# A change to a kernel

A Trainium2 kernel in raw Bass. Each change is traced through the code before it is run; then its result is given, and at the end why.

## The inputs

From the reference program:

~~~python
kernel_name = 'mk_seq_postln_d1_jaxref_r4_d74a36'
~~~

The reference program's inputs, by name, type and shape:

~~~text
L0_attn_x: float32 [4, 2048, 256]
L0_attn_W1q: float32 [256, 256]
L0_attn_b1q: float32 [256]
L0_attn_W2q: float32 [256, 256]
L0_attn_b2q: float32 [256]
L0_attn_W1k: float32 [256, 256]
L0_attn_b1k: float32 [256]
L0_attn_W2k: float32 [256, 256]
L0_attn_b2k: float32 [256]
L0_attn_W1v: float32 [256, 256]
L0_attn_b1v: float32 [256]
L0_attn_W2v: float32 [256, 256]
L0_attn_b2v: float32 [256]
L0_attn_ln_w: float32 [256]
L0_attn_ln_b: float32 [256]
L0_ffn_ln_gamma: float32 [256]
L0_ffn_ln_beta: float32 [256]
L0_ffn_mu: float32 [256, 16, 16]
L0_ffn_scale: float32 [1]
L0_ffn_w1: float32 [16, 256, 64]
L0_ffn_b1: float32 [16, 64]
L0_ffn_w2: float32 [16, 64, 256]
L0_ffn_b2: float32 [16, 256]
~~~

## The kernel

This version passes the check below. Parts that the changes do not touch are left out, as marked.

~~~python
from contextlib import ExitStack
import concourse.bass as bass
from concourse import mybir
F32 = mybir.dt.float32
F32R = mybir.dt.float32r
ALU = mybir.AluOpType
ACT = mybir.ActivationFunctionType
P = 128
GT = 4
LN_EPS = 1e-5
NORM_EPS = 1e-12
BANK = 512
QUAD, FOUR = 32, 4
def build(nc, x, xT, W1q, b1q, W2qT_b, W1k, b1k, W2kT_b, W1v, b1v, W2v, b2v, ln_w, ln_b,
          gamma, beta, mu, scale, w1, b1, w2, b2, out):
    B, T, D = x.shape
# ... lines 17 to 19 left out
    KB = D // P
    SB = ES // P
    TILES = B * T // P
    GROUPS = TILES // GT
    GB = GROUPS // B
# ... lines 25 to 30 left out
    out_t = out.rearrange("b (t p) d -> p (b t) d", p=P)
    top = ExitStack()
    with top:
# ... lines 34 to 38 left out
        with nc.sbuf_tensor("ET_hi", [P, GROUPS, SB * GT, P], F32R) as place:
            ET_hi = place
        x1_all = sb("x1_all", [P, TILES, D])
# ... lines 42 to 50 left out
        xn = [xn_all[:, q * GT * (D + 1):(q + 1) * GT * (D + 1)].rearrange("p (t d) -> p t d", t=GT)
# ... lines 52 to 86 left out
        PAIRS = E // 2
# ... lines 88 to 106 left out
        def pair_statistics(dve, a, r):
            take_statistics(dve, a, r)
            take_deviation(dve, a, r)
# ... lines 110 to 112 left out
        def take_deviation(dve, a, r):
            dve.wait_ge(o_stats, 2 * a + r + 1)
            nc.vector.tensor_scalar(ve_o[:, 2 * r:2 * r + 2],
                                    st_o[:, r, :].rearrange("p (t s) -> p t s", s=3)[:, :, 2],
                                    1.0 / D, LN_EPS * SCORE_DIV2, ALU.mult, ALU.add).then_inc(o_ve, 1)
        def weight_out(a, c):
            mean = st_o[:, c // 2, 3 * (c % 2) + 1:3 * (c % 2) + 2]
            nc.vector.scalar_tensor_tensor(out=out_tile(c), in0=out_tile(c), scalar=mean, in1=lnw_rows[:, :],
                                           op0=ALU.subtract, op1=ALU.mult).then_inc(o_weighted, 1)
        def add_out(dve, a, c):
# ... lines 123 to 127 left out
            nc.vector.scalar_tensor_tensor(out=z, in0=out_tile(c), scalar=rs_o[:, c:c + 1], in1=z,
                                           op0=ALU.mult, op1=ALU.add).then_inc(z_ready, 1)
# ... lines 130 to 135 left out
        def invert_o(pool, a, r):
            pool.wait_ge(o_ve, 2 * a + r + 1)
            pair = slice(2 * r, 2 * r + 2)
            pool.tensor_tensor(rs_o[:, pair], ve_o[:, pair], minus_half[:, pair], ALU.pow).then_inc(o_rs, 1)
        def pair_moments(st):
            return st.rearrange("p r (t s) -> p (r t) s", s=3)
        def z_deviation(dve, a, p):
# ... lines 143 to 145 left out
            nc.vector.tensor_scalar(ve_z[:, p, :], pair_moments(st_z[:, p, :, :])[:, :, 2], 1.0 / D, LN_EPS,
                                    ALU.mult, ALU.add).then_inc(z_ve, 1)
# ... lines 148 to 152 left out
        def apply_z(act, a, p, tiles):
            act.wait_ge(z_shift, a + 1)
            for t in tiles:
                xt = x1_all[:, bass.ds(GT * a + t, 1), :].rearrange("p o d -> p (o d)")
                nc.scalar.activation(xt, xt, ACT.Identity, scale=r_z[:, p, t:t + 1],
                                     bias=nm_z[:, p, t:t + 1]).then_inc(x1_ready, 1)
# ... lines 159 to 161 left out
        def invert_x1(pool, a, p):
            pool.wait_ge(z_rs, a + 1)
            pool.tensor_tensor(vinv[:, :], r_z[:, p, :], r_z[:, p, :], ALU.mult).then_inc(z_vinv, 1)
            pool.wait_ge(z_vinv, a + 1)
            pool.tensor_tensor(var_x1[:, :], var_z[:, p, :], vinv[:, :], ALU.mult).then_inc(x1_var, 1)
            pool.wait_ge(x1_var, a + 1)
            pool.tensor_tensor(ve_x1[:, :], var_x1[:, :], eps_cols[:, :], ALU.add).then_inc(x1_ve, 1)
# ... lines 169 to 171 left out
        def scale_tokens(k, q):
            for t in range(GT):
                tile = GT * k + t
                nc.vector.scalar_tensor_tensor(
                    out=xn[q][:, t, 0:D], in0=x1_all[:, bass.ds(tile, 1), :].rearrange("p o d -> p (o d)"),
                    scalar=r2_all[:, bass.ds(tile, 1)], in1=g_rows[:, :],
                    op0=ALU.mult, op1=ALU.mult).then_inc(tok_scaled, 1)
        def add_beta(engine, k, q):
            if k == 1:
                engine.wait_ge(tok_weighted, 1)
            else:
                engine.wait_ge(tok_scaled, GT if k == 0 else GT * k)
            engine.tensor_tensor(xn[q][:, :, 0:D], xn[q][:, :, 0:D],
                               b_rows[:, :].unsqueeze(1).to_broadcast([P, GT, D]), ALU.add).then_inc(xn_ready, 1)
# ... lines 186 to 191 left out
        def floor_norms(dve, k, q):
            dve.wait_ge(n2_ready, GT * k + GT + 1)
            nc.vector.tensor_scalar(n2_low[:, q, :], n2[:, q, :], NORM_EPS ** 2, None, ALU.max
                                    ).then_inc(n2_floored, 1)
# ... lines 196 to 198 left out
        def turn_xn(pe, k, q):
# ... lines 200 to 202 left out
            for kb in range(KB):
                for t in range(GT):
                    last = nc.tensor.transpose(xnT_ps[kb][:, t * P:(t + 1) * P],
                                               xn[q][:, t, kb * P:(kb + 1) * P], ident[:, :])
            last.then_inc(xnT_done, 1)
        def round_xnT(act, k, q):
# ... lines 209 to 216 stand in the diff
        with ExitStack() as attn:
            def asb(name, shape, dt=F32):
                return sb(name, shape, dt, attn)
# ... lines 220 to 222 left out
            staged = x1_all[:, TILES - 16:TILES, :].rearrange("p t d -> p (t d)")
# ... lines 224 to 347 left out
            K_SLOT, V_SLOT = 0, 3
# ... lines 349 to 352 left out
            tail_hi = [state_hi, h_hi[:, K_SLOT, :, 0:D], h_hi[:, K_SLOT, :, D:2 * D], h_hi[:, V_SLOT, :, 0:D]]
            tail_lo = [state_lo, h_lo[:, K_SLOT, :, 0:D], h_lo[:, K_SLOT, :, D:2 * D], h_lo[:, V_SLOT, :, 0:D]]
# ... lines 355 to 417 left out
            def _(pool):
# ... lines 419 to 436 left out
                def add_ln_b(g, pairs=range(2)):
# ... lines 438 to 440 left out
                    for r in pairs:
                        xp = x1_all[:, bass.ds(g * GT + 2 * r, 2), :]
                        pool.tensor_tensor(xp, xp, lnb_rows[:, :].unsqueeze(1).to_broadcast([P, 2, D]),
                                           ALU.add).then_inc(xb_ready, 1)
# ... lines 445 to 448 left out
                def split_ktok(g, m):
                    pool.wait_ge(ktok_rounded, 2 * g + m + 1)
                    pair = slice(2 * m, 2 * m + 2)
                    pool.tensor_tensor(ktok_lo[:, pair, :], k_tok[:, pair, 0:D], ktok_hi[:, pair, :].bitcast(F32),
                                       ALU.subtract).then_inc(ktok_split, 1)
                def split_v(g, m):
                    pool.wait_ge(v_rounded, 2 * g + m + 1)
                    pair = slice(2 * m, 2 * m + 2)
                    pool.tensor_tensor(v_lo[:, pair, :], v_tok[:, pair, :], v_hi[:, pair, :].bitcast(F32),
                                       ALU.subtract).then_inc(v_split, 1)
                def split_vsum(g, m):
                    pool.wait_ge(vsum_rounded, 2 * g + m + 1)
                    pair = slice(2 * m, 2 * m + 2)
# ... lines 462 to 466 left out
                def scale_mu():
                    pool.wait_ge(mu_copied, 1)
                    pool.tensor_tensor(mu_unit[:, :, :], mu_in[:, :, :],
                                       mu_rows_sb.unsqueeze(1).to_broadcast([P, KB, ES]), ALU.mult
# ... lines 471 to 475 left out
                def weight_tokens(q):
                    pool.wait_ge(tok_divided, GT)
                    pool.tensor_tensor(xn[q][:, :, 0:D], xn[q][:, :, 0:D],
                                       g_rows[:, :].unsqueeze(1).to_broadcast([P, GT, D]), ALU.mult
                                       ).then_inc(tok_weighted, 1)
# ... lines 481 to 488 stand in the diff
                        split_vsum(a, 0)
                    if attend and settle:
                        invert_z(pool, a - 1, j % 2)
                        invert_x1(pool, a - 1, j % 2)
                    if attend and not settle:
# ... lines 494 to 498 left out
                    if attend and settle:
# ... lines 500 to 530 left out
            def _(act):
# ... lines 532 to 535 left out
                def bias(n, m):
# ... lines 537 to 546 left out
                def hidden(g, j, n, m):
# ... lines 548 to 552 left out
                    nc.scalar.activation(exact, ps, ACT.Gelu, bias=bias(n, m)).then_inc(h_rounded, 1)
# ... lines 554 to 557 left out
                def round_ktok(g):
# ... lines 559 to 561 left out
                    for m in range(2):
                        pair = slice(2 * m, 2 * m + 2)
                        nc.scalar.copy(ktok_hi[:, pair, :], k_tok[:, pair, 0:D]).then_inc(ktok_rounded, 1)
                def round_vsum(g, m):
                    act.wait_ge(v_summed, GT * g + 2 * m + 1)
                    pair = slice(2 * m, 2 * m + 2)
                    nc.scalar.copy(vsum_hi[:, pair, :], v_sum[:, pair, :]).then_inc(vsum_rounded, 1)
                def round_v(g, m):
                    act.wait_ge(v_biased, 2 * g + m + 1)
                    pair = slice(2 * m, 2 * m + 2)
                    nc.scalar.copy(v_hi[:, pair, :], v_tok[:, pair, :]).then_inc(v_rounded, 1)
# ... lines 573 to 576 left out
                def round_state(ba, i, to=state_hi):
                    act.wait_ge(state_updated, CB * ba + i)
                    nc.scalar.copy(to[:, :, :], state_halves).then_inc(state_rounded, 1)
                def divide_tokens(k, q, tiles):
# ... lines 581 to 583 left out
                    for t in tiles:
                        tile = GT * k + t
                        nc.scalar.activation(xn[q][:, t, 0:D], x1_all[:, tile, :], ACT.Copy,
                                             scale=r2_all[:, tile:tile + 1]).then_inc(tok_divided, 1)
# ... lines 588 to 592 left out
                def mu_factors():
                    act.wait_ge(mu_rs, 1)
                    nc.scalar.activation(mu_fac[:, :], mu_inv[:, :], ACT.Copy, scale=scale_col[:, :]).then_inc(mu_scaled, 1)
                    act.wait_ge(mu_scaled, 1)
                    for sblk in range(SB):
                        nc.scalar.activation(mu_diag[:, sblk, :], ident[:, :], ACT.Copy,
                                             scale=mu_fac[:, sblk:sblk + 1]).then_inc(mu_spread, 1)
# ... lines 600 to 609 left out
                def body(g, j, ba, attend=True, project=True, settle=True, more=True):
# ... lines 611 to 629 left out
                    def follow(c):
                        i = GT * ja + c
                        if i + 1 < TB:
                            round_state(ba, i + 1)
# ... lines 634 to 637 left out
                    if attend and not settle:
                        mu_factors()
                        copy_mu_rows()
                    if attend:
                        round_masked(a)
# ... lines 643 to 650 stand in the diff
                    if attend:
                        round_vsum(a, 1)
                    hidden(g, j, WV1, 0)
                    if attend:
                        follow(1)
# ... lines 656 to 660 left out
                    if attend:
                        follow(2)
                        if settle and more:
# ... lines 664 to 683 left out
            def _(pe):
# ... lines 685 to 771 left out
                def scores(a, chunks):
                    if chunks[0] == 0:
                        if not (isinstance(a, int) and a == 0):
                            pe.wait_ge(masked_split, a)
                        pe.wait_ge(h_rounded, 6 * a + 4)
                    for c in chunks:
                        if c % 2 == 0:
                            pe.wait_ge(kT_moved[c // 2], 16 * FOUR * a + 16 * FOUR)
                        toks = slice(c * P, (c + 1) * P)
                        for kb in range(KB):
                            last = nc.tensor.matmul(scores_ps[:, toks], kT[:, c // 2, kb, c % 2, :], hq[:, kb, toks],
                                                    start=(kb == 0), stop=(kb == KB - 1))
                    if chunks[-1] == GT - 1:
                        last.then_inc(scores_done, 1)
                def read_state(ba, i, c, p, start, stop, hi=state_hi, lo=state_lo):
                    pe.wait_ge(state_split, CB * ba + i)
                    if c == 0:
                        pe.wait_ge(hkq_split, 4 * (GB * ba + i // GT) + 4)
                    toks = slice(c * P, (c + 1) * P)
                    for kb in range(KB):
                        last = split3(out_tile(c), (h_hi[:, p, kb, toks], h_lo[:, p, kb, toks]),
                                      (hi[:, kb, :], lo[:, kb, :]), start and kb == 0, stop and kb == KB - 1, shared=True)
                    return last
# ... lines 795 to 811 left out
                def carry(a, c, start):
                    pe.wait_ge(vsum_split, 2 * a + c // 2 + 1)
                    if isinstance(a, int) and a == 0 and c == 1:
                        pe.wait_ge(ones_rounded, 1)
                    nc.tensor.matmul(out_tile(c), ones_r[:, :], vsum_hi[:, c, :], start=start, stop=False,
                                     skip_group_check=True)
                    nc.tensor.matmul(out_tile(c), ones_r[:, :], vsum_lo[:, c, :], start=False, stop=False,
                                     skip_group_check=True)
                def chunk(a, ja, ba, c, p, updated=False):
# ... lines 821 to 831 left out
                    else:
                        attend_chunk(a, c, True, False)
                        carry(a, c, False)
                        last = read_state(ba, i, c, p, False, True)
# ... lines 836 to 838 left out
                def last_chunks(a, ja, ba, p):
                    i = GT * ja
                    def update(c):
                        pe.wait_ge(state_split, CB * ba + i + c)
                        update_state(a, c, False)
# ... lines 844 to 852 stand in the diff
                    scores(a, (0, 1))
                    update(0)
                    scores(a, (2, 3))
# ... lines 856 to 890 left out
                def body(g, j, ba, attend=True, project=True, settle=True, more=True):
# ... lines 892 to 904 left out
                    if opening:
                        scores(a, (0, 1))
                    elif attend:
                        scores(a, range(GT))
                    if not attend:
# ... lines 910 to 917 stand in the diff
                    if opening:
                        update_state(a, 0, True)
                    elif attend:
                        chunk(a, ja, ba, 0, p)
                    hidden(g, j, WV1, 0)
                    if opening:
                        chunk(a, ja, ba, 0, p, updated=True)
                    if attend:
                        chunk(a, ja, ba, 1, p)
# ... lines 927 to 945 left out
            def _(dve):
# ... lines 947 to 952 left out
                def bias(n, m):
# ... lines 954 to 972 left out
                def spread_b2k():
                    dve.wait_ge(fold_loaded, 16 * 2)
                    for kb in range(KB):
                        nc.vector.tensor_scalar(b2k_wide[:, kb, :], ones[:, :], w2k_in[:, kb, D:D + 1], None,
                                                ALU.mult).then_inc(b2k_spread, 1)
# ... lines 978 to 996 left out
                def bias_v(g, j, m):
# ... lines 998 to 1000 left out
                    nc.vector.tensor_tensor(v_tok[:, 2 * m:2 * m + 2, :],
                                            job_bank(j, V2[m])[:, :].rearrange("p (t d) -> p t d", t=2),
                                            b2v_rows[:, :].unsqueeze(1).to_broadcast([P, 2, D]),
                                            ALU.add).then_inc(v_biased, 1)
# ... lines 1005 to 1018 left out
                def close_sum(g, j):
                    if j < GB - 1:
                        dve.wait_ge(v_summed, GT * g + GT - 1)
                        dve.wait_ge(vsum_split, 2 * g + 1)
                        nc.vector.scalar_tensor_tensor(out=v_sum[:, 0, :], in0=v_tok[:, GT - 1, :],
                                                       scalar=k_tok[:, GT - 1, D:D + 1], in1=v_sum[:, GT - 1, :],
                                                       op0=ALU.mult, op1=ALU.add).then_inc(v_summed, 1)
# ... lines 1026 to 1036 left out
                def split_state(ba, i, hi=state_hi, lo=state_lo):
                    dve.wait_ge(state_rounded, CB * ba + i)
# ... lines 1039 to 1044 left out
                def exponent_shift():
                    dve.wait_ge(moe_loaded, 16 * 6)
                    nc.vector.tensor_scalar(shift[:, :], scale_col[:, :], -1.0, None, ALU.mult).then_inc(scale_neg, 1)
                    dve.wait_ge(scale_neg, 1)
                    nc.vector.tensor_tensor(shift[:, :], shift[:, :], scale_col[:, :], ALU.min).then_inc(shift_ready, 1)
                def body(g, j, ba, attend=True, project=True, settle=True, more=True):
                    a, ja = g - 1, (j - 1) % GB
                    p = ja % 2
                    def follow(c):
                        i = GT * ja + c + 1
                        if i < TB:
                            split_state(ba, i)
# ... lines 1057 to 1063 left out
                        split_masked(a)
                    if attend:
                        sum_v(a, ja, 1)
# ... lines 1067 to 1077 stand in the diff
                        exponent_shift()
                    if attend:
                        if settle:
                            shift_z(dve, a - 1, 1 - p)
                        pair_statistics(dve, a, 0)
                        follow(1)
# ... lines 1084 to 1123 left out
                        z_statistics(a, p, 1)
                        z_deviation(dve, a, p)
                def last_body(a, ba):
# ... lines 1127 to 1132 stand in the diff
                    tail_state(2)
                    sum_v(a, ja, 2)
# ... lines 1135 to 1143 stand in the diff
                split_first_x()
                dve.wait_ge(masks_ready, 1)
                spread_b2k()
# ... lines 1147 to 1151 left out
                body(1, 1, 0, settle=False)
                with dve.Fori(0, B - 1) as b:
# ... lines 1154 to 1166 left out
        with ExitStack() as moe:
            def msb(name, shape, dt=F32):
                return sb(name, shape, dt, moe)
            def msem(name):
                return sem(name, moe)
            with nc.sbuf_tensor("ET_lo", [P, GROUPS, SB * GT, P], F32R) as place:
# ... lines 1173 to 1175 left out
            rinv = msb("rinv", [P, TILES])
            blank = msb("blank", [P, 12])
            with nc.sbuf_tensor("x1_over_xnT", [P, 2, GT, D], F32) as place:
# ... lines 1179 to 1183 left out
            SPLIT = (1, 2, 3)
            FIRST = GB * SPLIT[0]
            SPLIT_GROUPS = range(FIRST, GB * SPLIT[-1] + GB)
            AGAIN = 2 * GB
            x1_spill = nc.dram_tensor("x1_spill", [len(SPLIT_GROUPS), P, GT, D], F32, kind="Internal").ap()
            x1_again = [e_turn[0][:, :, :, :, :].rearrange("p f s t c -> p (f s t c)"),
# ... lines 1190 to 1193 left out
            x1_again = {FIRST + n: place.rearrange("p (t d) -> p t d", d=D) for n, place in enumerate(x1_again)}
            x1_spilled = [msem(f"x1_spilled{i}") for i in range(2)]
            x1_reloaded = [msem(f"x1_reloaded{i}") for i in range(2)]
            e_rounded = msem("e_rounded")
            e_split = msem("e_split")
            so_split = msem("so_split")
# ... lines 1200 to 1205 left out
            with nc.sbuf_tensor("so_hi", [P, B, SB, D], F32R) as place:
                so_hi = place
            w1_sb = msb("w1_sb", [P, KB, E, H])
            w1_loaded = msem("w1_loaded")
            w2_loaded = msem("w2_loaded")
            ones_set = msem("ones_set")
            logits_done = msem("logits_done")
            e_ready = msem("e_ready")
            e_turned = msem("e_turned")
            e_moved = [msem(f"e_moved{i}") for i in range(2)]
            tile_folded = msem("tile_folded")
            half_folded = msem("half_folded")
            rinv_ready = msem("rinv_ready")
            colinv_ready = msem("colinv_ready")
            slot_in_ready = msem("slot_in_ready")
            slot_in_turned = msem("slot_in_turned")
            slot_inT_ready = msem("slot_inT_ready")
# ... lines 1223 to 1230 left out
            hs_blank = [hs.rearrange("p r (b e s) -> p r b e s", b=B, e=2)[w * H:(w + 1) * H, :, :, 1 - w, :]
                        for w in range(2)]
            hs_blanked = msem("hs_blanked")
# ... lines 1234 to 1236 left out
            hs_done = msem("hs_done")
            hs_biased = msem("hs_biased")
            hs_ready = msem("hs_ready")
            soT_done = msem("soT_done")
            soT_ready = msem("soT_ready")
# ... lines 1242 to 1248 stand in the diff
            nm_y = msb("nm_y", [P, 2, GT])
            mixed = msem("mixed")
            y_summed = msem("y_summed")
            mix_scaled = msem("mix_scaled")
            y_added = msem("y_added")
            y_stats = msem("y_stats")
            y_ve = msem("y_ve")
            y_rs = msem("y_rs")
            y_shift = msem("y_shift")
            y_normed = msem("y_normed")
            stored = [msem(f"stored{q}") for q in range(GB)]
            mix_ps = [bank[0:4], bank[4:8]]
# ... lines 1261 to 1266 stand in the diff
                for kb in range(KB):
                    sp.dma_start(w1_sb[:, kb, :, :], w1[:, kb * P:(kb + 1) * P, :].rearrange("e p h -> p e h")
                                 ).then_inc(w1_loaded, 16)
                def exchange_e(g):
                    sp.wait_ge(e_turned, GT * g + 2 * GT)
                    for j in range(FOUR):
                        quad = slice(QUAD * j, QUAD * j + QUAD)
# ... lines 1274 to 1276 left out
                def spill_x1(g):
# ... lines 1278 to 1281 left out
                    sp.dma_start(x1_spill[n], x1_all[:, GT * g:GT * g + GT, :]).then_inc(x1_spilled[n % 2], 16)
                def reload_x1(g):
# ... lines 1284 to 1294 left out
                    sp.dma_start(x1_again[g], x1_spill[n]).then_inc(x1_reloaded[n % 2], 16)
                for g in range(GROUPS):
                    if g + GB - 1 in SPLIT_GROUPS:
# ... lines 1298 to 1304 left out
                for g in range(FIRST, AGAIN):
                    reload_x1(g)
                for k in range(LAST):
# ... lines 1308 to 1319 stand in the diff
                                                  (slot_inT_ready, SB))):
                    pool.memset(blank[:, n:n + 1], 0.0).then_inc(starts, at)
                for q in range(GB):
                    pool.memset(xn[q][:, :, D:D + 1], 1.0).then_inc(ones_set, 1)
                def split_e(g):
                    pool.wait_ge(e_rounded, g - FIRST + 1)
                    exact = ET_all[:, g, :, :]
                    pool.tensor_tensor(ET_lo[:, g, :, :], exact, ET_hi[:, g, :, :].bitcast(F32), ALU.subtract
                                       ).then_inc(e_split, 1)
                def route(b, last):
                    for q in range(GB):
# ... lines 1331 to 1339 left out
                        if b == 0 and q == 0:
                            xp = x1_all[:, GT * (GROUPS - 1) + 2:GT * GROUPS, :]
                            pool.tensor_tensor(xp, xp, lnb_rows[:, :].unsqueeze(1).to_broadcast([P, 2, D]),
                                               ALU.add).then_inc(xb_ready, 1)
# ... lines 1344 to 1353 left out
                for b in range(1, B - 1):
                    route(b, last=False)
                route(B - 1, last=True)
# ... lines 1357 to 1360 left out
                    pool.memset(hs_blank[w], 0.0).then_inc(hs_blanked, 1)
                pool.wait_ge(hs_blanked, 2)
                for g in range(GROUPS - GB + 1, GROUPS):
# ... lines 1364 to 1381 stand in the diff
                    tiles = slice(2 * pair, 2 * pair + 2)
# ... lines 1383 to 1390 stand in the diff
            def _(act):
                def exps(b, t):
                    q = t // GT % GB
# ... lines 1394 to 1396 left out
                    nc.scalar.activation(e_tok[:, t % 4, :], log_ps[t % 2][:, 0:ES], ACT.Exp, bias=shift[:, :],
                                         scale=xinv[:, q, t % GT:t % GT + 1],
# ... lines 1399 to 1441 left out
                route(B - 1, last=True)
                for half in range(2):
# ... lines 1444 to 1446 left out
                    pairs = slice(half * PAIRS // 2, (half + 1) * PAIRS // 2)
                    nc.scalar.activation(hs[:, pairs, :], hs[:, pairs, :], ACT.Gelu).then_inc(hs_ready, 1)
                round_e(GROUPS - 1)
                for n in range(4):
                    act.wait_ge(so_done, n + 1)
                    nc.scalar.copy(so_hi[:, n, :, :] if n in SPLIT else so[:, n, :, :], so_ps[n][:, :].rearrange("p (s d) -> p s d", s=SB)
# ... lines 1453 to 1467 stand in the diff
                for k in range(LAST):
                    scale_mix(k)
# ... lines 1470 to 1482 stand in the diff
                def logits(b, t):
                    q = t // GT % GB
                    toks = slice((t % GT) * P, (t % GT + 1) * P)
                    if t % GT == 0:
# ... lines 1487 to 1536 left out
                for r in range(PAIRS):
                    pe.wait_ge(slot_inT_ready, SB * B + 1 + r // 4)
# ... lines 1539 to 1555 left out
                for n in range(B):
                    pe.wait_ge(soT_ready, 3 * B + n + 1)
# ... lines 1558 to 1565 left out
                for k in range(GROUPS):
                    for t in range(GT):
                        if k == 0:
                            pe.wait_ge(so_ready, t + 1)
                        if k > 1 and t < SUMMED:
                            pe.wait_ge(y_summed, SUMMED * (k - 2) + t + 1)
# ... lines 1572 to 1591 left out
            def _(dve):
# ... lines 1593 to 1641 left out
                def normalise_slots(b):
                    if b < B - 1:
                        dve.wait_ge(tile_folded, TB * b + 2 * TB)
                    for s in range(SB):
# ... lines 1646 to 1651 left out
                        nc.vector.tensor_scalar(slot_in[:, s, :], fold_ps(b)[s][:, 0:D], colinv[:, s:s + 1], None,
                                                ALU.mult).then_inc(slot_in_ready, 1)
                    nc.vector.reciprocal(rinv[:, bass.ds(TB * b, TB)], rsum[:, bass.ds(TB * b, TB)]
                                         ).then_inc(rinv_ready, 1)
# ... lines 1656 to 1669 left out
                for half in range(2):
                    dve.wait_ge(hs_done, half + 1)
                    pairs = slice(half * PAIRS // 2, (half + 1) * PAIRS // 2)
                    for w in range(2):
                        rows = slice(w * H, (w + 1) * H)
                        ps = bank[2 + half][rows, :].rearrange("p (r b e s) -> p r b e s", b=B, e=2, s=S)
                        nc.vector.tensor_tensor(hs_block[w][:, pairs, :, :], ps[:, :, :, w, :],
                                                b1T[rows, pairs].unsqueeze(2).unsqueeze(3).to_broadcast(
                                                    [H, PAIRS // 2, B, S]), ALU.add).then_inc(hs_biased, 1)
                for half in range(2):
                    for db in range(KB):
                        dve.wait_ge(soT_done, KB * half + db + 1)
                        eh = slice(half * E // 2, (half + 1) * E // 2)
                        for n in range(B):
                            nc.vector.tensor_tensor(
                                soT[:, db, n, half * P:(half + 1) * P].rearrange("p (r e s) -> p r e s", e=2, s=S),
                                bank[(4, 0)[db] + half][:, :].rearrange("p (r n e s) -> p r n e s", n=B, e=2, s=S
                                                                        )[:, :, n, :, :],
                                b2T[:, db, eh].rearrange("p (r e) -> p r e", e=2).unsqueeze(3
                                    ).to_broadcast([P, PAIRS // 2, 2, S]), ALU.add).then_inc(soT_ready, 1)
                for n in SO_ORDER:
                    dve.wait_ge(so_ready, n + 1)
# ... lines 1692 to 1768 stand in the diff
_NAMES = ["L0_attn_" + n for n in _INS[:15]] + ["L0_ffn_" + n for n in _INS[15:]]
def kernel(**inputs):
    import numpy as _np
# ... lines 1772 to 1791 left out
~~~

## The check

Each version is built for the chip and then run in the instruction-level simulator with its race detector on. The run must end, and the outputs must be finite and agree with the reference within bounds. A version can fail by a data race, a semaphore race, a deadlock, NaN or inf, wrong values, a read of memory that it has not written, or a refusal by the build. The simulator fills memory that was never written with NaN and refuses most reads of bytes that still belong to an earlier tile.

## Change 1, to the kernel above

~~~diff
--- before.py
+++ after.py
@@ -209,8 +209,8 @@
             act.wait_ge(xnT_done, k + 1)
             for kb in range(KB):
                 nc.scalar.copy(xnT_hi[q % 2][:, kb, :], xnT_ps[kb][:, :]).then_inc(xnT_rounded, 1)
-        def split_xnT(dve, k, q):
-            for kb in range(KB):
+        def split_xnT(dve, k, q, halves=range(KB)):
+            for kb in halves:
                 dve.wait_ge(xnT_rounded, KB * k + kb + 1)
                 nc.vector.tensor_tensor(xnT_lo[q % 2][:, kb, :], xnT_ps[kb][:, :],
                                         xnT_hi[q % 2][:, kb, :].bitcast(F32), ALU.subtract).then_inc(xnT_split, 1)
@@ -481,8 +481,8 @@
                 def body(g, j, ba, attend=True, project=True, settle=True, more=True):
                     a = g - 1
                     if not project:
+                        add_beta(pool, 1, 1)
                         split_vsum(a, 1)
-                        add_beta(pool, 1, 1)
                         invert_norms(pool, 0, 0, minus_half[:, :])
                         return
                     if attend:
@@ -643,8 +643,10 @@
                     else:
                         round_m()
                     hidden(g, j, WQ1, 0)
+                    if attend and not settle:
+                        follow(0)
                     hidden(g, j, WQ1, 1)
-                    if attend:
+                    if attend and settle:
                         follow(0)
                     if attend and not settle:
                         round_mu()
@@ -844,9 +846,9 @@
                     def read(c):
                         if c % 2 == 0:
                             pe.wait_ge(z_ready, GT * a + c + 2)
-                        carry(a, c, c % 2 == 0)
-                        read_state(ba, i + c, c, p, False, False, tail_hi[c], tail_lo[c])
+                        read_state(ba, i + c, c, p, c % 2 == 0, False, tail_hi[c], tail_lo[c])
                     def attend(c):
+                        carry(a, c, False)
                         attend_chunk(a, c, False, True).then_inc(chunk_done, 1)
                     pe.wait_ge(k_biased, GT * a + GT)
                     turn_xn(pe, 0, 0)
@@ -910,8 +912,8 @@
                         fold_weights()
                     hidden(g, j, WQ1, 0)
                     if opening:
+                        scores(a, (2, 3))
                         spread_mu_factors()
-                        scores(a, (2, 3))
                     hidden(g, j, WQ1, 1)
                     if opening:
                         pe.wait_ge(mu_copied, 1)
@@ -1067,11 +1069,14 @@
                         sum_v(a, ja, 2)
                     if not attend:
                         split_m()
+                    if attend and not settle:
+                        follow(0)
                     split_h(g, j, WQ1, 0)
                     if not more:
                         scale_tokens(0, 0)
                     if attend:
-                        follow(0)
+                        if settle:
+                            follow(0)
                         close_sum(a, ja)
                     split_h(g, j, WQ1, 1)
                     if not attend:
@@ -1127,6 +1132,7 @@
                     ja, p = (GB - 1), (GB - 1) % 2
                     def tail_state(c):
                         split_state(ba, GT * ja + c, tail_hi[c], tail_lo[c])
+                    floor_norms(dve, 0, 0)
                     tail_state(1)
                     mask_scores(a)
                     sum_v(a, ja, 1)
@@ -1135,9 +1141,9 @@
                     split_masked(a)
                     add_out(dve, a - 1, 2)
                     add_out(dve, a - 1, 3)
+                    split_xnT(dve, 0, 0, (0,))
                     tail_state(3)
-                    floor_norms(dve, 0, 0)
-                    split_xnT(dve, 0, 0)
+                    split_xnT(dve, 0, 0, (1,))
                     dve.wait_ge(v_split, 2 * GROUPS)
                     scale_tokens(2, 2)
                 split_weight(WK1)
@@ -1242,7 +1248,8 @@
             so_ps = [bank[n] for n in (6, 7, 2, 3)]
             so_done = msem("so_done")
             so_ready = msem("so_ready")
-            y = xn
+            y = {k: x1_again[k] if k in SPLIT_GROUPS else x1_all[:, GT * k:GT * k + GT, :] for k in range(GROUPS)}
+            scaled = [xn[q][:, GT - 1, 0:D] for q in range(GB)]
             st_y = msb("st_y", [P, 2, 2, 6])
             ve_y = msb("ve_y", [P, 2, GT])
             rs_y = msb("rs_y", [P, 2, GT])
@@ -1261,6 +1268,7 @@
             SUMMED = GT - 1
             LAST = GROUPS - 1
             last_normed = msem("last_normed")
+            last_stored = msem("last_stored")
             block = moe.enter_context(nc.Block())
             @block.sync
             def _(sp):
@@ -1308,12 +1316,15 @@
                     if k + AGAIN in SPLIT_GROUPS:
                         reload_x1(k + AGAIN)
                     sp.wait_ge(y_normed, GT * k + GT)
-                    sp.dma_start(out_t[:, GT * k:GT * k + GT, :], y[k % GB][:, :, 0:D]).then_inc(stored[k % GB], 16)
-                sp.wait_ge(last_normed, 3)
-                sp.dma_start(out_t[:, GT * LAST + 2:GT * LAST + 4, :], y[LAST % GB][:, 2:4, 0:D]
-                             ).then_inc(stored[LAST % GB], 16)
+                    if k >= GB:
+                        sp.wait_ge(stored[k % GB], 16 * (k // GB))
+                    sp.dma_start(out_t[:, GT * k:GT * k + GT, :], y[k]).then_inc(stored[k % GB], 16)
+                sp.wait_ge(last_normed, GT)
+                sp.dma_start(out_t[:, GT * LAST + 2:GT * LAST + 4, :], y[LAST][:, 2:4, :]
+                             ).then_inc(last_stored, 16)
+                sp.wait_ge(last_stored, 16)
                 for q in range(GB):
-                    sp.wait_ge(stored[q], 16 * B + (16 if q == LAST % GB else 0))
+                    sp.wait_ge(stored[q], 16 * B)
             @block.gpsimd
             def _(pool):
                 for n, (starts, at) in enumerate(((e_ready, 2), (tile_folded, TB), (e_turned, GT),
@@ -1364,18 +1375,20 @@
                     split_e(g)
                 def add_residual(k):
                     pool.wait_ge(mix_scaled, k + 1)
-                    if k > 0:
-                        pool.wait_ge(y_shift, k)
-                    yk = y[k % GB][:, SUMMED, 0:D]
-                    x1 = x1_all[:, GT * k + SUMMED, :]
                     if k in SPLIT_GROUPS:
                         pool.wait_ge(x1_reloaded[(k - FIRST) % 2], 16 * ((k - FIRST) // 2 + 1))
-                        x1 = x1_again[k][:, SUMMED, :]
-                    pool.tensor_tensor(yk, yk, x1, ALU.add).then_inc(y_added, 1)
+                    pool.tensor_tensor(y[k][:, SUMMED, :], scaled[k % GB], y[k][:, SUMMED, :], ALU.add
+                                       ).then_inc(y_added, 1)
                 def invert_deviation(k):
                     pool.wait_ge(y_ve, k + 1)
                     pool.tensor_tensor(rs_y[:, k % 2, :], ve_y[:, k % 2, :], minus_half[:, :], ALU.pow
                                        ).then_inc(y_rs, 1)
+                def shift_y(k):
+                    pool.wait_ge(y_rs, k + 1)
+                    pool.scalar_tensor_tensor(
+                        out=nm_y[:, k % 2, :],
+                        in0=st_y[:, k % 2, :, :].rearrange("p r (t s) -> p (r t) s", s=3)[:, :, 1], scalar=-1.0,
+                        in1=rs_y[:, k % 2, :], op0=ALU.mult, op1=ALU.mult).then_inc(y_shift, 1)
                 def invert_pair_deviation(pair):
                     pool.wait_ge(y_normed, GT * (LAST - 1))
                     pool.wait_ge(y_ve, LAST + pair + 1)
@@ -1383,8 +1396,12 @@
                     pool.tensor_tensor(rs_y[:, LAST % 2, tiles], ve_y[:, LAST % 2, tiles], minus_half[:, 0:2], ALU.pow
                                        ).then_inc(y_rs, 1)
                 for k in range(LAST):
+                    if k > 0:
+                        invert_deviation(k - 1)
+                        shift_y(k - 1)
                     add_residual(k)
-                    invert_deviation(k)
+                invert_deviation(LAST - 1)
+                shift_y(LAST - 1)
                 for pair in range(2):
                     invert_pair_deviation(pair)
             @block.scalar
@@ -1453,15 +1470,15 @@
                                    ).then_inc(so_ready, 1)
                 def scale_mix(k):
                     if k >= GB:
-                        act.wait_ge(stored[k % GB], 16 * (k // GB))
+                        act.wait_ge(y_added, k - GB + 1)
                     act.wait_ge(mixed, GT * k + SUMMED + 1)
                     tile = GT * k + SUMMED
-                    nc.scalar.activation(y[k % GB][:, SUMMED, 0:D], mix_ps[k % 2][SUMMED][:, 0:D], ACT.Copy,
+                    nc.scalar.activation(scaled[k % GB], mix_ps[k % 2][SUMMED][:, 0:D], ACT.Copy,
                                          scale=rinv[:, tile:tile + 1]).then_inc(mix_scaled, 1)
                 def norm_y(k):
                     act.wait_ge(y_shift, k + 1)
                     for t in range(GT):
-                        yt = y[k % GB][:, t, 0:D]
+                        yt = y[k][:, t, :]
                         nc.scalar.activation(yt, yt, ACT.Identity, scale=rs_y[:, k % 2, t:t + 1],
                                              bias=nm_y[:, k % 2, t:t + 1]).then_inc(y_normed, 1)
                 act.wait_ge(rinv_ready, B)
@@ -1470,13 +1487,8 @@
                     if k > 0:
                         norm_y(k - 1)
                 norm_y(LAST - 1)
-                act.wait_ge(y_shift, LAST + 1)
-                yt = y[LAST % GB][:, 1, 0:D]
-                nc.scalar.activation(yt, yt, ACT.Identity, scale=rs_y[:, LAST % 2, 1:2],
-                                     bias=nm_y[:, LAST % 2, 1:2]).then_inc(y_normed, 1)
-                act.wait_ge(last_normed, 1)
-                act.wait_ge(y_normed, GT * LAST + 1)
-                act.dma_start(out_t[:, GT * LAST:GT * LAST + 2, :], y[LAST % GB][:, 0:2, 0:D]
+                act.wait_ge(last_normed, 2)
+                act.dma_start(out_t[:, GT * LAST:GT * LAST + 2, :], y[LAST][:, 0:2, :]
                               ).then_inc(stored[LAST % GB], 16)
             @block.tensor
             def _(pe):
@@ -1692,77 +1704,62 @@
                     nc.vector.tensor_tensor(so_lo[n - SPLIT[0]],
                                             so_ps[n][:, :].rearrange("p (s d) -> p s d", s=SB),
                                             so_hi[:, n, :, :].bitcast(F32), ALU.subtract).then_inc(so_split, 1)
-                def sum_y(k, tiles=range(SUMMED)):
-                    if k >= GB:
-                        dve.wait_ge(stored[k % GB], 16 * (k // GB))
+                def sum_y(k, tiles):
                     if k in SPLIT_GROUPS:
                         dve.wait_ge(x1_reloaded[(k - FIRST) % 2], 16 * ((k - FIRST) // 2 + 1))
                     for t in tiles:
                         tile = GT * k + t
                         dve.wait_ge(mixed, tile + 1)
                         nc.vector.scalar_tensor_tensor(
-                            out=y[k % GB][:, t, 0:D], in0=mix_ps[k % 2][t][:, 0:D], scalar=rinv[:, tile:tile + 1],
-                            in1=x1_again[k][:, t, :] if k in SPLIT_GROUPS else x1_all[:, tile, :],
-                            op0=ALU.mult, op1=ALU.add).then_inc(y_summed, 1)
-                def y_statistics(k):
-                    for pair in range(2):
-                        dve.wait_ge(y_summed, SUMMED * k + 2 + pair)
-                        if pair == 1:
-                            if k == LAST - 1:
-                                sum_y(LAST, (0,))
-                            dve.wait_ge(y_added, k + 1)
-                        nc.vector.bn_stats(st_y[:, k % 2, pair, :],
-                                           y[k % GB][:, 2 * pair:2 * pair + 2, 0:D].rearrange("p t d -> p d t")
-                                           ).then_inc(y_stats, 1)
+                            out=y[k][:, t, :], in0=mix_ps[k % 2][t][:, 0:D], scalar=rinv[:, tile:tile + 1],
+                            in1=y[k][:, t, :], op0=ALU.mult, op1=ALU.add).then_inc(y_summed, 1)
+                def moments(k, pairs):
+                    return st_y[:, k % 2, pairs, :].rearrange("p r (t s) -> p (r t) s", s=3)
+                def pair_statistics(k, pair):
+                    dve.wait_ge(y_summed, SUMMED * k + 2 * pair + (1 if pair == 1 and k < LAST else 2))
+                    if pair == 1 and k < LAST:
+                        dve.wait_ge(y_added, k + 1)
+                    if pair == 0 and k > 1:
+                        dve.wait_ge(y_shift, k - 1)
+                    nc.vector.bn_stats(st_y[:, k % 2, pair, :],
+                                       y[k][:, 2 * pair:2 * pair + 2, :].rearrange("p t d -> p d t")
+                                       ).then_inc(y_stats, 1)
+                def deviation(k):
                     dve.wait_ge(y_stats, 2 * k + 2)
-                    nc.vector.tensor_scalar(ve_y[:, k % 2, :],
-                                            st_y[:, k % 2, :, :].rearrange("p r (t s) -> p (r t) s", s=3)[:, :, 2],
-                                            1.0 / D, LN_EPS, ALU.mult, ALU.add).then_inc(y_ve, 1)
-                def shift_y(k):
-                    dve.wait_ge(y_rs, k + 1)
-                    nc.vector.scalar_tensor_tensor(
-                        out=nm_y[:, k % 2, :],
-                        in0=st_y[:, k % 2, :, :].rearrange("p r (t s) -> p (r t) s", s=3)[:, :, 1], scalar=-1.0,
-                        in1=rs_y[:, k % 2, :], op0=ALU.mult, op1=ALU.mult).then_inc(y_shift, 1)
-                dve.wait_ge(rinv_ready, B)
-                def pair_statistics_y(pair):
-                    st = st_y[:, LAST % 2, pair, :]
-                    dve.wait_ge(y_summed, SUMMED * LAST + 2 * pair + 2)
-                    nc.vector.bn_stats(st, y[LAST % GB][:, 2 * pair:2 * pair + 2, 0:D].rearrange("p t d -> p d t")
-                                       ).then_inc(y_stats, 1)
+                    st = moments(k, slice(0, 2))
+                    nc.vector.tensor_scalar(ve_y[:, k % 2, :], st[:, :, 2], 1.0 / D, LN_EPS, ALU.mult, ALU.add
+                                            ).then_inc(y_ve, 1)
+                def pair_deviation(pair):
                     dve.wait_ge(y_stats, 2 * LAST + pair + 1)
                     nc.vector.tensor_scalar(ve_y[:, LAST % 2, 2 * pair:2 * pair + 2],
-                                            st.rearrange("p (t s) -> p t s", s=3)[:, :, 2],
+                                            moments(LAST, slice(pair, pair + 1))[:, :, 2],
                                             1.0 / D, LN_EPS, ALU.mult, ALU.add).then_inc(y_ve, 1)
-                def shift_pair_y(pair):
-                    dve.wait_ge(y_rs, LAST + pair + 1)
-                    tiles = slice(2 * pair, 2 * pair + 2)
-                    nc.vector.scalar_tensor_tensor(
-                        out=nm_y[:, LAST % 2, tiles],
-                        in0=st_y[:, LAST % 2, pair, :].rearrange("p (t s) -> p t s", s=3)[:, :, 1], scalar=-1.0,
-                        in1=rs_y[:, LAST % 2, tiles], op0=ALU.mult, op1=ALU.mult).then_inc(y_shift, 1)
                 def norm_last_y(t):
                     pair = t // 2
                     dve.wait_ge(y_rs, LAST + pair + 1)
-                    yt = y[LAST % GB][:, t, 0:D]
+                    yt = y[LAST][:, t, :]
                     mean = st_y[:, LAST % 2, pair, 3 * (t % 2) + 1:3 * (t % 2) + 2]
                     nc.vector.tensor_scalar(yt, yt, mean, rs_y[:, LAST % 2, t:t + 1],
                                             ALU.subtract, ALU.mult).then_inc(last_normed, 1)
+                dve.wait_ge(rinv_ready, B)
                 for k in range(LAST):
-                    sum_y(k)
+                    sum_y(k, (0,))
                     if k > 0:
-                        shift_y(k - 1)
-                    y_statistics(k)
+                        pair_statistics(k - 1, 1)
+                        deviation(k - 1)
+                    sum_y(k, (1, 2))
+                    pair_statistics(k, 0)
+                sum_y(LAST, (0,))
+                pair_statistics(LAST - 1, 1)
+                deviation(LAST - 1)
                 sum_y(LAST, (1,))
-                pair_statistics_y(0)
-                sum_y(LAST, (2,))
-                shift_y(LAST - 1)
-                sum_y(LAST, (3,))
-                pair_statistics_y(1)
-                shift_pair_y(0)
-                norm_last_y(0)
-                norm_last_y(2)
-                norm_last_y(3)
+                pair_statistics(LAST, 0)
+                pair_deviation(0)
+                sum_y(LAST, (2, 3))
+                pair_statistics(LAST, 1)
+                pair_deviation(1)
+                for t in range(GT):
+                    norm_last_y(t)
         return nc
 _INS = ["x", "W1q", "b1q", "W2q", "b2q", "W1k", "b1k", "W2k", "b2k", "W1v", "b1v", "W2v", "b2v", "ln_w", "ln_b",
         "ln_gamma", "ln_beta", "mu", "scale", "w1", "b1", "w2", "b2"]
~~~

### Trace

1. Hunks in order.
 - `split_xnT` gains `halves`; it touches `xnT_lo`, `xnT_ps`, `xnT_split`.
 - Pool tail: `add_beta(pool, 1, 1)` now precedes `split_vsum(a, 1)`.
 - ACT opening body: `follow(0)` (`state_updated`, `state_rounded`) moves ahead of `hidden(g, j, WQ1, 1)`.
 - PE tail: `carry` moves from `read(c)` to `attend(c)`; the start flag goes to `read_state`.
 - PE opening: `scores(a, (2, 3))` goes before `spread_mu_factors()`.
 - DVE opening: `follow(0)` goes before `split_h(g, j, WQ1, 0)`.
 - DVE tail: `floor_norms` moves to the front; `split_xnT` is cut in halves around `tail_state(3)`.
 - `y` becomes the residual memory (`x1_all` or `x1_again`); `scaled` is tile 3 of each `xn[q]`.
 - `last_stored` is added; SP stores wait on `stored[k % GB]` themselves.
 - Pool: `add_residual` works in place, and `shift_y` comes over from DVE.
 - ACT: `scale_mix` waits `y_added`; ACT's last normalisation is dropped and its DMA waits `last_normed` 2.
 - DVE: the `stored` waits are removed, statistics are pipelined by pairs, and all four last tiles are normalised here.

2. PE tail. Does the bank still get a clearing matmul first? `read_state(..., c % 2 == 0, False, ...)` passes `start and kb == 0`, so the first product of each even tile opens the shared bank. The odd tile follows without start. `carry(a, c, False)` then accumulates, and `attend_chunk(..., True)` closes. The `z_ready` wait still precedes the even read. `carry` keeps its `vsum_split` wait. The clearing order is sound.

3. Pool tail. Can `add_beta` starve `split_vsum`? It waits `tok_weighted` 1, raised by pool's own `weight_tokens`, which waits `tok_divided`. The call site of `weight_tokens` is left out. The new PE order wants `vsum_split` later, which fits the swap. No printed line makes a cycle.

4. Opening. Could the earlier `follow(0)` close a cycle? ACT waits `state_updated` 1. PE reaches `update_state(a, 0, True)` after `hidden(WQ1, 1)` and `mu_copied` 1. ACT calls `mu_factors` and `copy_mu_rows` before this `follow(0)`. DVE now holds `split_h(WQ1, 0)` until state 1 is rounded; a cycle would need PE's `hidden(WQ1, 1)` or `update_state` to wait for that split. Those wait lines are left out. `scores(a, (2, 3))` waits `kT_moved[1]` and `h_rounded` 4; its producers are also left out. Open, with no fault visible.

5. DVE tail. The two calls cover kb 0 and kb 1, with waits `KB * k + kb + 1`, so `xnT_split` gets the same total. `floor_norms` waits `n2_ready` 5, whose producer is not printed.

6. Sizes for the last block. `SPLIT = (1, 2, 3)` with `so_ps` of four entries gives B = 4. `xn[2]` is used, so GB is at least 3; the hand run takes GB = 4, GROUPS = 16, LAST = 15, FIRST = 4, AGAIN = 8.

7. In-place `y`. Who fills `y[k]` first? For k = 0 to 3 it is `x1_all`; for k = 4 to 15 it is `x1_again[k]`, reloaded by SP, and both `sum_y` and `add_residual` wait `x1_reloaded`. For k = 0 to 14 `sum_y` writes tiles 0 to 2 and pool tile 3, which are disjoint. The places of `x1_again` and the guards inside `reload_x1` are partly left out, so reuse of a place cannot be checked.

8. `scaled`. Does `scale_mix(4)` overwrite `scaled[0]` too early? It waits `y_added` 1, raised by `add_residual(0)`, the only reader. At k = 14 it waits `y_added` 11, which is group 10. Closed by `act.wait_ge(y_added, k - GB + 1)`.

9. Statistics counts. k = 0: pair 0 waits `y_summed` 2, pair 1 waits 3 and `y_added` 1. k = 14: 44 and 45. LAST: `45 + 2` = 47 after tile 1, and `45 + 4` = 49 after tile 3. All are reachable. `st_y[k % 2]` is reused at k = 2 after `y_shift` 1, when pool has read group 0; at 15 after `y_shift` 14.

10. `rs_y` and `nm_y`. `invert_deviation(k)` overwrites what `norm_y(k - 2)` read. ACT issues `norm_y(k - 2)` before `scale_mix(k)`; the Trainium skill's TensorE page says ACT is strict FIFO. `mix_scaled`, `y_added`, `y_stats` and `y_ve` then lead to pool. At LAST pool waits `y_normed` 56, group 13's completion. Pool's `scalar_tensor_tensor` has SBUF operands only, so the PSUM ban does not bite; the Trainium skill does not say whether that form is refused on Pool. Its self-dependency has `y_rs` waited.

11. Loop deadlock? Pool at k does `invert_deviation(k - 1)`, needing DVE `deviation(k - 1)`, needing `y_added` k, which came a trip earlier. DVE at k = 1 sums tile 0 of group 1 before that deviation, needing only `mixed`. At the end ACT waits `last_normed` 2, DVE gives it, and SP waits 4. No cycle.

12. `stored[3]`. Increments: SP stores 3, 7 and 11, then ACT's DMA for tiles 0 and 1 of group 15, all on `stored[LAST % GB]`. Waits: SP trip 7 for 16, trip 11 for 32, final 64. Can ACT's increment meet the trip 11 wait? Intended are stores 3 and 7; store 3 plus ACT's DMA also make 32. An order of ACT's DMA after SP's trip 11 wait would rule that out.

13. Look for that order. ACT's DMA waits `last_normed` 2, from DVE, which depends on `y_rs`, `y_summed`, `mixed` and `x1_reloaded`. None is raised by SP except `x1_reloaded`. SP issues the reload of group 15 in trip 7, through `if k + AGAIN in SPLIT_GROUPS`, before that trip's own `stored[3]` wait. No later trip issues a reload. Compute's former link back from SP was `dve.wait_ge(stored[k % GB], 16 * (k // GB))` in `sum_y`, which at k = 15 asked for 48, and ACT's own wait in `scale_mix`. Both are deleted.

14. Does another printed line restore it? `y_normed` runs from ACT to SP, the wrong direction. `last_stored` is private to SP. `scale_mix` now waits `y_added` where it waited `stored`. With in-place `y` there is no back-pressure, so SP may sit at trip 7 or 11 while ACT reaches its DMA. The trip 7 wait for 16 and trip 11 wait for 32 are both unordered with ACT's +16. The DMA page of the Trainium skill warns that DMAs in flight sharing one semaphore can fill each other's counts, and that completion is not FIFO.

15. The old final wait summed two unordered DMAs, but asked for all of them, so no substitution was possible. The new final wait of 64 is likewise a full total; the ambiguity lies in the intermediate wait of trip 11. For stored[0] to [2] every increment is SP's own, each preceded by a wait for the previous one, so those are ordered.

16. Weighing. Data paths of the in-place residual close on printed waits. The open points are the hidden `x1_again` guards and the opening's possible cycle. The firmest finding is `stored[3]`: ACT's last DMA increments a semaphore on which SP has intermediate waits with nothing ordering the two, since the `stored` waits in `sum_y` went away. It depends on no hidden value beyond group counts. A typical schedule passes it in time, but a detector that judges ordering should report it, so a semaphore race is the forecast.

Verdict before the run: it fails with a semaphore race (chance of passing: 38 in 100).

### Result

The version was refused by the build.

~~~text
ValueError: I-4585: Engine Pool is invalid for TensorScalarPtr instruction. Must be DVE. A scalar_tensor_tensor runs only on the Vector engine (DVE), and the compiler refuses the program. Use nc.vector.scalar_tensor_tensor
  line 1786, in kernel: build(nc, *args)
  line 1328, in build: @block.gpsimd
  line 1401, in _: shift_y(k - 1)
  line 1388, in shift_y: pool.scalar_tensor_tensor(
~~~

## Trying a fix

The build refuses `pool.scalar_tensor_tensor` in `shift_y`, called as `shift_y(k - 1)`: such an instruction must run on DVE. The change set it off by moving `shift_y` to Pool; step 10 left this open. No other printed Pool line has the form. A repair can put the product on DVE after `y_rs` k + 1; the old DVE instruction supplies it, where a Pool form in `tensor_tensor` products would take a negating operand and another semaphore. Behind this refusal, the new local `pair_statistics(k, pair)` in the Vector block hides the outer `pair_statistics(dve, a, r)`, which `route` calls before the local is bound, so the local needs another name. Steps 12 to 15 found a separate fault: ACT's DMA raises `stored[3]`, on which SP waits for 16 and 32. Counting that DMA on `last_stored`, awaited for its total, mends it.

~~~diff
--- before.py
+++ after.py
@@ -1323,7 +1323,7 @@
                 sp.dma_start(out_t[:, GT * LAST + 2:GT * LAST + 4, :], y[LAST][:, 2:4, :]
                              ).then_inc(last_stored, 16)
-                sp.wait_ge(last_stored, 16)
+                sp.wait_ge(last_stored, 32)
                 for q in range(GB):
-                    sp.wait_ge(stored[q], 16 * B)
+                    sp.wait_ge(stored[q], 16 * (B - 1 if q == LAST % GB else B))
             @block.gpsimd
             def _(pool):
@@ -1384,10 +1384,4 @@
                     pool.tensor_tensor(rs_y[:, k % 2, :], ve_y[:, k % 2, :], minus_half[:, :], ALU.pow
                                        ).then_inc(y_rs, 1)
-                def shift_y(k):
-                    pool.wait_ge(y_rs, k + 1)
-                    pool.scalar_tensor_tensor(
-                        out=nm_y[:, k % 2, :],
-                        in0=st_y[:, k % 2, :, :].rearrange("p r (t s) -> p (r t) s", s=3)[:, :, 1], scalar=-1.0,
-                        in1=rs_y[:, k % 2, :], op0=ALU.mult, op1=ALU.mult).then_inc(y_shift, 1)
                 def invert_pair_deviation(pair):
                     pool.wait_ge(y_normed, GT * (LAST - 1))
@@ -1399,8 +1393,6 @@
                     if k > 0:
                         invert_deviation(k - 1)
-                        shift_y(k - 1)
                     add_residual(k)
                 invert_deviation(LAST - 1)
-                shift_y(LAST - 1)
                 for pair in range(2):
                     invert_pair_deviation(pair)
@@ -1490,5 +1482,5 @@
                 act.wait_ge(last_normed, 2)
                 act.dma_start(out_t[:, GT * LAST:GT * LAST + 2, :], y[LAST][:, 0:2, :]
-                              ).then_inc(stored[LAST % GB], 16)
+                              ).then_inc(last_stored, 16)
             @block.tensor
             def _(pe):
@@ -1716,5 +1708,5 @@
                 def moments(k, pairs):
                     return st_y[:, k % 2, pairs, :].rearrange("p r (t s) -> p (r t) s", s=3)
-                def pair_statistics(k, pair):
+                def y_pair_statistics(k, pair):
                     dve.wait_ge(y_summed, SUMMED * k + 2 * pair + (1 if pair == 1 and k < LAST else 2))
                     if pair == 1 and k < LAST:
@@ -1735,4 +1727,9 @@
                                             moments(LAST, slice(pair, pair + 1))[:, :, 2],
                                             1.0 / D, LN_EPS, ALU.mult, ALU.add).then_inc(y_ve, 1)
+                def shift_y(k):
+                    dve.wait_ge(y_rs, k + 1)
+                    nc.vector.scalar_tensor_tensor(
+                        out=nm_y[:, k % 2, :], in0=moments(k, slice(0, 2))[:, :, 1], scalar=-1.0,
+                        in1=rs_y[:, k % 2, :], op0=ALU.mult, op1=ALU.mult).then_inc(y_shift, 1)
                 def norm_last_y(t):
                     pair = t // 2
@@ -1746,16 +1743,19 @@
                     sum_y(k, (0,))
                     if k > 0:
-                        pair_statistics(k - 1, 1)
+                        y_pair_statistics(k - 1, 1)
                         deviation(k - 1)
                     sum_y(k, (1, 2))
-                    pair_statistics(k, 0)
+                    if k > 0:
+                        shift_y(k - 1)
+                    y_pair_statistics(k, 0)
                 sum_y(LAST, (0,))
-                pair_statistics(LAST - 1, 1)
+                y_pair_statistics(LAST - 1, 1)
                 deviation(LAST - 1)
                 sum_y(LAST, (1,))
-                pair_statistics(LAST, 0)
+                shift_y(LAST - 1)
+                y_pair_statistics(LAST, 0)
                 pair_deviation(0)
                 sum_y(LAST, (2, 3))
-                pair_statistics(LAST, 1)
+                y_pair_statistics(LAST, 1)
                 pair_deviation(1)
                 for t in range(GT):
~~~

DVE accepts the restored form, and `route` reaches the outer `pair_statistics` again. In trip k, `shift_y(k - 1)` follows `deviation(k - 1)`, so Pool can raise `y_rs` without a cycle; the `y_shift` waits count earlier shifts only. `stored[3]` ends at 48 and `last_stored` at 32. The risks are faults that the refused build hid: the opening's `follow(0)` order, the tail's matmul order, and the `x1_again` places behind left-out guards. They weigh noticeably. Chance of passing: 68 in 100.

The patched version passed the check.

The run confirms that the patched version builds and passes, though it was not run on a chip. The patch cures the fault. It gives up the change's move of `shift_y` to Pool: DVE waits for `y_rs` again. `pool.tensor_tensor` products are another place to mend. That `route` calls the outer `pair_statistics` rests on a left-out line. No run tested the rename or the `last_stored` hunks alone, so neither is proven.

## Why change 1 failed

The rule that decides the case is one of instruction form, and the build's message states it: a `scalar_tensor_tensor` is accepted on DVE alone. No order of events matters, since the build stops while it emits the Pool block. Before the change the same product was issued as `nc.vector.scalar_tensor_tensor`, so its engine protected it.

On a chip. The build refuses this version, so no program exists and nothing reaches a chip.

The trace in hindsight. Step 10 reached the place and let it go: it checked that the operands are in SBUF and that `y_rs` is waited for, but left open whether Pool accepts the form, and step 16 did not list that among the open points. The printed code gave a warning: every other printed `scalar_tensor_tensor` is on `nc.vector`, while the printed Pool arithmetic uses `tensor_tensor`. That pattern suggests the rule; the message states it. Step 4 is wrong on one wait: `pe.wait_ge(h_rounded, 6 * a + 4)` stands under `if chunks[0] == 0`, so `scores(a, (2, 3))` itself waits only on `kT_moved[1]`, and the wait for `h_rounded` 4 is made by the earlier `scores(a, (0, 1))`. This did not decide the case.

The semaphore race of steps 12 to 15 comes later than any build refusal, so it could not be first. Its count holds: for GB = 4, store 3 plus ACT's DMA also reach the 32 that trip 11 waits for. No run had that race in a program that was built. The patched version does not have it, because ACT's DMA now increments `last_stored`, awaited for its full 32, and `stored[LAST % GB]` expects `B - 1` stores.

To carry over. When an instruction moves from DVE to Pool, check first that Pool accepts that instruction form, before checking memories or waits; a `scalar_tensor_tensor` is accepted only on DVE, while `tensor_tensor` builds on Pool with the operations and operands that this kernel gives it there.
